# A change to a kernel

A Trainium2 kernel in raw Bass for eight cores. Each change is traced through the code before it is run; then its result is given, and at the end why.

## The inputs

From the reference program:

~~~python
kernel_name = 'mk_seq_postln_d1_jaxref_1024_eec7fc'
def setup_inputs(seed: int = 0):
    np.random.seed(seed)
    _w = jnp.asarray
    def _L0_attn_setup():
        import jax, jax.numpy as jnp
        import numpy as np
        B, T, C = (2, 2048, 1024)
        N_HEAD = 16
        HEAD_DIM = C // N_HEAD
        ATTN_MODE = 'local'
        LOCAL_ATTN_CTX = 256
        def build_mask(n, attn_mode, local_attn_ctx):
            i = jnp.arange(n)[:, None]
            j = jnp.arange(n)[None, :]
            causal = j <= i
            if attn_mode == 'all':
                return causal
            if attn_mode == 'local':
                return causal & (j >= i - local_attn_ctx)
            if attn_mode == 'strided':
                return causal & (j % local_attn_ctx == 0)
            raise ValueError(attn_mode)
        key = jax.random.key(seed)
        k1, k2, k3 = jax.random.split(key, 3)
        s = 0.02
        return {'x': jax.random.normal(k1, (B, T, C), dtype=jnp.float32), 'W_attn': jax.random.normal(k2, (C, 3 * C), dtype=jnp.float32) * s, 'b_attn': jnp.zeros((3 * C,), dtype=jnp.float32), 'W_proj': jax.random.normal(k3, (C, C), dtype=jnp.float32) * s, 'b_proj': jnp.zeros((C,), dtype=jnp.float32)}
    _L0_attn_in = _L0_attn_setup()
    def _L0_ffn_setup():
        import jax, jax.numpy as jnp
        import numpy as np
        LN_EPS = 1e-12
        key = jax.random.key(seed)
        ks = jax.random.split(key, 8)
        B, S, H, I, E = (4, 2048, 1024, 4096, 8)
        sH = 1.0 / np.sqrt(H)
        sI = 1.0 / np.sqrt(I)
        return {'hidden_states': jax.random.normal(ks[0], (B, S, H), dtype=jnp.float32), 'Wr': jax.random.uniform(ks[1], (E, H), jnp.float32, -sH, sH), 'W1': jax.random.uniform(ks[2], (E, H, I), jnp.float32, -sH, sH), 'b1': jax.random.uniform(ks[3], (E, I), jnp.float32, -sH, sH), 'Wo': jax.random.uniform(ks[4], (I, H), jnp.float32, -sI, sI), 'bo': jax.random.uniform(ks[5], (H,), jnp.float32, -sI, sI), 'gamma': jnp.ones((H,), jnp.float32), 'beta': jnp.zeros((H,), jnp.float32)}
    _L0_ffn_in = _L0_ffn_setup()
    _d = {
        "L0_attn_x": _L0_attn_in["x"],
        "L0_attn_W_attn": _L0_attn_in["W_attn"],
        "L0_attn_b_attn": _L0_attn_in["b_attn"],
        "L0_attn_W_proj": _L0_attn_in["W_proj"],
        "L0_attn_b_proj": _L0_attn_in["b_proj"],
        "L0_ffn_Wr": _L0_ffn_in["Wr"],
        "L0_ffn_W1": _L0_ffn_in["W1"],
        "L0_ffn_b1": _L0_ffn_in["b1"],
        "L0_ffn_Wo": _L0_ffn_in["Wo"],
        "L0_ffn_bo": _L0_ffn_in["bo"],
        "L0_ffn_gamma": _L0_ffn_in["gamma"],
        "L0_ffn_beta": _L0_ffn_in["beta"],
    }
    _x0 = _d["L0_attn_x"]
    _d["L0_attn_x"] = jax.random.normal(jax.random.fold_in(jax.random.key(seed), 1), (2, 8192, 1024), dtype=_x0.dtype)
    del _x0
    return _d
~~~

## The kernel

This version passes the check below. Parts that the changes do not touch are left out, as marked.

~~~python
import numpy as np
import ml_dtypes
from contextlib import ExitStack
import concourse.bass as bass
import concourse.mybir as mybir
from concourse.bass import IndirectOffsetOnAxis
from concourse.bass_utils import run_bass_kernel_spmd
F32 = mybir.dt.float32
BF16 = mybir.dt.bfloat16
U32 = mybir.dt.uint32
I32 = mybir.dt.int32
AF = mybir.ActivationFunctionType
ALU = mybir.AluOpType
AX = mybir.AxisListType
NCORES = 8
B, T, C = 2, 8192, 1024
TCORE = 2048
HALO = 256
NTT = 16
NTQ = 18
NH, HD = 16, 64
W3 = 384
FF = 4096
NE = 8
NP = 23
NJ = 24
BANK = 32768
BIG = 65536.0
NKC = 8
NEG = -1.0e30
NSL = 8
EPS1 = 1e-5
EPS2 = 1e-12
CHUNKS = [list(range(4 * c2, min(4 * c2 + 4, NTQ))) for c2 in range(5)]
def qtiles(ch):
    return [2, 3] if ch == 0 else CHUNKS[ch]
def build_program():
    nc = bass.Bass("TRN2", target_bir_lowering=False)
    d_x = nc.dram_tensor("x_ext", [NTQ * 128, C], F32, kind="ExternalInput").ap()
    d_wa = nc.dram_tensor("w_attn", [C, 3 * C], F32, kind="ExternalInput").ap()
    d_ba = nc.dram_tensor("b_attn", [3 * C], F32, kind="ExternalInput").ap()
    d_wp = nc.dram_tensor("w_proj", [C, C], F32, kind="ExternalInput").ap()
    d_bp = nc.dram_tensor("b_proj", [C], F32, kind="ExternalInput").ap()
    d_wrt = nc.dram_tensor("wr_t", [C, NE], F32, kind="ExternalInput").ap()
    d_w = nc.dram_tensor("w_all", [NE + 1, 8, 128, 4096], F32, kind="ExternalInput").ap()
    d_b1 = nc.dram_tensor("b1_rows", [NE, 4, 128, 1024], F32, kind="ExternalInput").ap()
    d_bo = nc.dram_tensor("bo", [C], F32, kind="ExternalInput").ap()
    d_gam = nc.dram_tensor("gamma", [C], F32, kind="ExternalInput").ap()
    d_bet = nc.dram_tensor("beta", [C], F32, kind="ExternalInput").ap()
    d_msk = nc.dram_tensor("masks", [3, 128, W3], F32, kind="ExternalInput").ap()
    d_out = nc.dram_tensor("out", [TCORE, C], F32, kind="ExternalOutput").ap()
    d_x1 = nc.dram_tensor("x1_scratch", [TCORE, C], F32, kind="Internal").ap()
    d_idx = nc.dram_tensor("idx_scratch", [TCORE], F32, kind="Internal").ap()
    d_wb = nc.dram_tensor("w_bf", [NE + 1, 8, 128, 4096], BF16, kind="Internal").ap()
    d_xg = nc.dram_tensor("xg_scratch", [NP * 128, C], BF16, kind="Internal").ap()
    d_h = nc.dram_tensor("h_scratch", [NP * 128, FF], BF16, kind="Internal").ap()
# ... lines 57 to 60 left out
    row_f32 = np.concatenate([
        np.arange(NE), 128 * np.arange(1, 16), np.tril(np.ones((NE, NE))).reshape(-1),
        np.arange(NJ), 128 * np.arange(8)]).astype(np.float32)
    lane_f32 = (np.arange(128) + BIG).astype(np.float32)[:, None]
    cst = nc.inline_tensor(np.concatenate([np.tile(row_f32[None, :], (128, 1)), lane_f32], 1),
                           "cst_f32").ap()
    ident_f32 = nc.inline_tensor(np.eye(128, dtype=np.float32), "ident_f32").ap()
    st = ExitStack()
    sb = lambda name, shape, dt: st.enter_context(nc.sbuf_tensor(name, shape, dt))
    sem = lambda name: st.enter_context(nc.semaphore(name))
# ... lines 71 to 74 left out
    t_wrt = sb("wrt", [128, NKC * NE], F32)
# ... lines 76 to 84 left out
    q_wb = sem("q_wb")
# ... lines 86 to 115 left out
    SETUP = 16 * 11
    GSETUP = 16 * 5
    WSEM = 16 * NKC
    a_st = ExitStack()
    asb = lambda name, shape, dt: a_st.enter_context(nc.sbuf_tensor(name, shape, dt))
# ... lines 121 to 148 left out
    aps = lambda name, shape, dt: a_st.enter_context(nc.psum_tensor(name, shape, dt))
# ... lines 150 to 154 left out
    def row(sl):
        return stream[:, (sl % NSL) * C:(sl % NSL + 1) * C]
    def bcast_src(dap, off, n):
        return bass.AP(dap.tensor, off, [[0, 128], [1, n]])
    def n_x(tq):
        return 16 * (tq // 6 + 1)
    def n_group(tt, g):
        return 4 * tt + g + 1
    def n_head(tt, g, h):
        return 16 * tt + 4 * g + h + 1
    def n_trb(tt, g, sub):
        return 9 * tt + 2 * g + sub + 1
# ... lines 167 to 171 left out
        for kc in range(NKC):
# ... lines 173 to 192 left out
    def attn_gpsimd(e):
# ... lines 194 to 197 left out
        for q_w, off in ((q_wk, C), (q_wv, 2 * C), (q_wq, 0)):
# ... lines 199 to 201 left out
        for kc in range(NKC):
            e.dma_start(t_wpb[:, kc * C:(kc + 1) * C],
                        d_wp[kc * 128:(kc + 1) * 128, :]).then_inc(q_wsetup, 16)
        for x in range(NE + 1):
            for c in range(8):
                e.dma_start(d_wb[x, c].rearrange("p (k i) -> (p k) i", i=2048),
                            d_w[x, c].rearrange("p (k i) -> (p k) i", i=2048)).then_inc(q_wb, 16)
# ... lines 209 to 213 left out
        e.wait_ge(q_wb, 16 * 8 * (NE + 1))
    def attn_scalar(e):
        e.wait_ge(q_setup, SETUP)
        for ch, tiles in enumerate(CHUNKS):
            wc = len(tiles) * 128
            qoff = 256 if ch == 0 else 0
            for tq in tiles:
                e.wait_ge(q_x[tq % 6], n_x(tq))
                if tq >= 2:
                    e.wait_ge(s_trp, tq - 1)
                e.copy(t_xc[:, (tq % 2) * C:(tq % 2 + 1) * C], row(tq)).then_inc(s_cast, 1)
            s0 = tiles[0] % NSL
            for fc in range(NKC):
                if fc % 4 == 0:
                    e.wait_ge(s_kmm, NKC * ch + fc + 4)
                kdst = (t_kring[:].rearrange("p (s c) -> p s c", s=NSL)
                        [:, s0:s0 + len(tiles), fc * 128:(fc + 1) * 128])
                ksrc = p_sc4[fc % 4][:, 0:wc].rearrange("p (t c) -> p t c", c=128)
                e.activation(kdst, ksrc, AF.Identity,
                             bias=t_bqk[:, 8 + fc:9 + fc]).then_inc(s_kev, 1)
            e.wait_ge(s_bqs, 1)
            for fc in range(NKC):
                if fc % 4 == 0:
                    e.wait_ge(s_qmm, NKC * ch + fc + 4)
                e.activation(t_q4[:, fc * 512 + qoff:fc * 512 + wc],
                             p_sc4[fc % 4][:, qoff:wc], AF.Identity, scale=0.125,
                             bias=t_bqs[:, fc:fc + 1]).then_inc(s_qev, 1)
            for tq in qtiles(ch):
                tt = tq - 2
                for g in range(4):
                    e.wait_ge(s_mask, n_head(tt, g, 3))
                    if n_group(tt, g) > 2:
                        e.wait_ge(s_red, n_group(tt, g) - 2)
                        e.wait_ge(s_pt, 2 * (n_group(tt, g) - 2))
                    e.activation(t_prob[:, (g % 2) * 4 * W3:(g % 2 + 1) * 4 * W3],
                                 t_scf[:], AF.Exp).then_inc(s_exp, 1)
                e.wait_ge(s_ln, 8 * tt + 7)
                e.activation(t_stat[:, 4:5], t_stat[:, 3:4], AF.Ln).then_inc(s_rs, 1)
                e.wait_ge(s_rs, 2 * tt + 1)
                e.activation(t_stat[:, 5:6], t_stat[:, 4:5], AF.Exp,
                             scale=-0.5).then_inc(s_rs, 1)
# ... lines 255 to 387 left out
        for kc in range(NKC):
# ... lines 389 to 503 left out
    cursor = [18944]
    def at(name, shape, dt):
        t = nc.alloc_sbuf_tensor_at(name, shape, dt, offset=cursor[0])
        cursor[0] += -(-shape[1] * (2 if dt == BF16 else 4) // 32) * 32
        return t
    t_cst = at("cst", [128, 120], F32)
    t_ustr = at("ustrict", [128, 128], BF16)
    t_ones = at("ones", [128, 128], BF16)
    t_bo = at("bo_bc", [128, C], F32)
    t_gam = at("gam_bc", [128, C], F32)
    t_bet = at("bet_bc", [128, C], F32)
# ... lines 515 to 518 left out
    k_row = t_cst[:, 111:119]
    k_p = t_cst[:, 119:120]
    t_xg = at("xg", [128, 2 * C], BF16)
    t_xgT = at("xgT", [128, 2 * C], BF16)
# ... lines 523 to 535 left out
    t_pr = at("pr", [128, NJ * NE], F32)
    t_ej = at("ej", [128, NJ], F32)
    t_chg = at("chg", [128, NJ], F32)
    t_wr = at("wrow", [128, NJ], F32)
    t_br = at("brow", [128, NJ], F32)
    t_miss = at("miss", [128, NJ], F32)
    t_wi = at("wi", [128, 8 * NP], I32)
    t_bi = at("bi", [128, 4 * NP], I32)
    t_hst = at("hst", [128, 2 * FF], BF16)
    t_stat2 = at("stat2", [128, 2 * 32], F32)
    t_wo = at("wo", [128, BANK], BF16)
    first = cursor[0]
    t_bank = at("bank", [128, BANK], BF16)
    t_b1 = at("b1row", [128, FF], F32)
    cursor[0] = first
    t_hg = at("hg", [128, 2 * FF], BF16)
    t_hT = at("hT", [128, 2 * FF], BF16)
# ... lines 553 to 558 left out
    ps_st = ExitStack()
    p2 = [ps_st.enter_context(nc.psum_tensor(f"p2_{i}", [128, 1024], F32)) for i in range(4)]
    p_h = [p2[i][:] for i in range(3)]
    p_t = p2[3][:, 0:512].bitcast(BF16)
# ... lines 563 to 566 left out
    q_vec = sem("q_vec")
    q_idl = sem("q_idl")
    q_xb = [sem(f"q_xb{i}") for i in range(8)]
    q_sc = [sem(f"q_sc{i}") for i in range(8)]
    q_w = [sem(f"q_w{i}") for i in range(8)]
    q_b = [sem(f"q_b{c}") for c in range(4)]
    q_w0 = [sem(f"q_w0_{i}") for i in range(8)]
    q_b0 = [sem(f"q_b0_{c}") for c in range(4)]
    q_wo = sem("q_wo")
    q_gx = [sem("q_gx0"), sem("q_gx1")]
    q_hs = [sem("q_hs0"), sem("q_hs1")]
# ... lines 578 to 583 left out
    s_tb = sem("s_tb")
    s_xt = sem("s_xt")
    s_xe = sem("s_xe")
    s_hm = sem("s_hm")
    s_bias = sem("s_bias")
    s_gel = sem("s_gel")
# ... lines 590 to 598 left out
    NTAB = 18
    def run(i):
        return t_bank[:, i * 4096:(i + 1) * 4096]
    def b1(c):
        return t_b1[:, c * 1024:(c + 1) * 1024]
    def je(ap):
        return ap.rearrange("p (j e) -> p j e", e=NE)
    def je_row(ap):
        return ap.rearrange("p e -> p () e").broadcast_to([128, NJ, NE])
    def je_col(ap):
        return ap.rearrange("p j -> p j ()").broadcast_to([128, NJ, NE])
    def ffn_sync(e):
        e.dma_start(t_idx[:], bass.AP(d_idx.tensor, 0, [[1, 128], [128, NTT]]),
                    allow_slow_non_contiguous=True).then_inc(q_idl, 16)
        for i in range(8):
            e.dma_start(run(i), d_wb[0, i]).then_inc(q_w0[i], 16)
            if i % 2 == 1:
                e.dma_start(b1(i // 2), d_b1[0, i // 2]).then_inc(q_b0[i // 2], 16)
        for j in range(NP):
            if j >= 2:
                e.wait_ge(s_xt, j - 1)
            else:
                for t in range(8):
                    e.wait_ge(q_sc[t], 32)
            e.dma_start(t_xg[:, (j % 2) * C:(j % 2 + 1) * C],
                        d_xg[j * 128:(j + 1) * 128, :]).then_inc(q_gx[j % 2], 16)
            if j == 4:
                for i in range(8):
                    e.dma_start(t_wo[:, i * 4096:(i + 1) * 4096],
                                d_wb[NE, i]).then_inc(q_wo, 16)
            if j >= 1:
                e.wait_ge(s_gel, 4 * j)
                e.dma_start(d_h[(j - 1) * 128:j * 128, :],
                            t_hst[:, ((j - 1) % 2) * FF:((j - 1) % 2 + 1) * FF]
                            ).then_inc(q_hs[(j - 1) % 2], 16)
        e.wait_ge(s_gel, 4 * NP)
        e.dma_start(d_h[(NP - 1) * 128:NP * 128, :], t_hst[:, 0:FF]).then_inc(q_hs[0], 16)
        e.wait_ge(s_hm, 8 * NP)
        e.wait_ge(s_bias, 4 * NP)
        for tt in range(NTT):
            if tt >= 2:
                e.wait_ge(s_xa, 2 * tt - 2)
            e.dma_start(t_x1[:, (tt % 2) * C:(tt % 2 + 1) * C],
                        d_x1[tt * 128:(tt + 1) * 128, :]).then_inc(q_x1[tt % 2], 16)
            if tt >= 1:
                e.wait_ge(s_of, tt)
                e.dma_start(d_out[(tt - 1) * 128:tt * 128, :],
                            t_o[:, ((tt - 1) % 2) * C:((tt - 1) % 2 + 1) * C]
                            ).then_inc(q_o[(tt - 1) % 2], 16)
        e.wait_ge(s_of, NTT)
        e.dma_start(d_out[(NTT - 1) * 128:NTT * 128, :], t_o[:, C:2 * C]).then_inc(q_o[1], 16)
        e.wait_ge(q_o[0], 16 * 8)
        e.wait_ge(q_o[1], 16 * 8)
    def bound(e, name, top):
        r = e.alloc_register(name)
        e.reg_mov(r, top)
        return e.snap(r)
    def ffn_gpsimd(e):
        h_top = bound(e, "h_top", NP * 128 - 1)
        w_top = bound(e, "w_top", NE * 1024 - 1)
        b_top = bound(e, "b_top", NE * 512 - 1)
        for t in range(8):
            e.dma_start(t_hst[:, t * C:(t + 1) * C],
                        d_x1[t * 128:(t + 1) * 128, :]).then_inc(q_xb[t], 16)
        for t in range(NTT):
            if t == 0:
                e.wait_ge(s_tb, 10)
            e.wait_ge(q_xb[t % 8], 16 * (t // 8 + 1))
            e.indirect_dma_start(
                d_xg, IndirectOffsetOnAxis(ap=t_sloti[:, t:t + 1], axis=0),
                t_hst[:, (t % 8) * C:(t % 8 + 1) * C], None,
                bounds_check=h_top, oob_is_err=False).then_inc(q_sc[t % 8], 16)
            if t < 8:
                e.wait_ge(q_sc[t], 16)
                e.dma_start(t_hst[:, t * C:(t + 1) * C],
                            d_x1[(t + 8) * 128:(t + 9) * 128, :]).then_inc(q_xb[t], 16)
        e.wait_ge(s_tb, NTAB)
        w_rows = d_wb.rearrange("e i p k -> (e i p) k")
        b_rows = d_b1.rearrange("e c p k -> (e c p) k")
        for j in range(NP - 1):
            for i in range(8):
                e.wait_ge(s_hm, 8 * j + i + 1)
                e.indirect_dma_start(
                    run(i), None, w_rows,
                    IndirectOffsetOnAxis(ap=t_wi[:, i * NP + j:i * NP + j + 1], axis=0),
                    bounds_check=w_top, oob_is_err=False).then_inc(q_w[i], 16)
                if i % 2 == 1:
                    c = i // 2
                    e.wait_ge(s_bias, 4 * j + c + 1)
                    e.indirect_dma_start(
                        b1(c), None, b_rows,
                        IndirectOffsetOnAxis(ap=t_bi[:, c * NP + j:c * NP + j + 1], axis=0),
                        bounds_check=b_top, oob_is_err=False).then_inc(q_b[c], 16)
        e.wait_ge(s_hm, 8 * NP)
        e.wait_ge(s_bias, 4 * NP)
        e.wait_ge(q_vec, 16 * 3)
        e.wait_ge(q_hs[0], 16 * 12)
        e.wait_ge(q_hs[1], 16 * 11)
        for tt in range(-1, NTT):
            k = tt + 1
            if k < NTT:
                if k >= 2:
                    e.wait_ge(s_ht, 4 * (k - 1))
                e.indirect_dma_start(
                    t_hg[:, (k % 2) * FF:(k % 2 + 1) * FF], None,
                    d_h, IndirectOffsetOnAxis(ap=t_sloti[:, k:k + 1], axis=0),
                    bounds_check=h_top, oob_is_err=False).then_inc(q_hg[k % 2], 16)
            if tt < 0:
                continue
            x0 = (tt % 2) * C
            e.wait_ge(q_x1[tt % 2], 16 * (tt // 2 + 1))
            if tt >= 2:
                e.wait_ge(s_v, 11 * (tt - 1))
            e.tensor_tensor(t_xbo[:, x0:x0 + C], t_x1[:, x0:x0 + C], t_bo[:],
                            op=ALU.add).then_inc(s_xa, 1)
            e.tensor_tensor(t_xbe[:, x0:x0 + C], t_x1[:, x0:x0 + C], t_bet[:],
                            op=ALU.add).then_inc(s_xa, 1)
    def ffn_tensor(e):
        e.wait_ge(q_cst, 16 * 4)
        e.wait_ge(s_oh, 2)
        e.matmul(p_rank[:, 0:17 * NE], t_ustr[:], t_oh[:], start=True, stop=False)
        for t in range(NTT):
            nb = 16 - t
            mm = e.matmul(p_rank[:, (t + 1) * NE:17 * NE].rearrange("p (b e) -> p b e", e=NE),
                          t_ones[:],
                          t_oh[:, t * NE:(t + 1) * NE].rearrange("p e -> p () e")
                          .broadcast_to([128, nb, NE]),
                          start=False, stop=(t == NTT - 1))
        mm.then_inc(s_rkm, 1)
        e.wait_ge(q_gx[0], 16)
        ffn_transpose(e, 0)
        for j in range(NP):
            e.wait_ge(s_xe, j + 1)
            for c in range(4):
                g = 4 * j + c
                if g >= 3:
                    e.wait_ge(s_gel, g - 2)
                for half in range(2):
                    i = 2 * c + half
                    if j == 0:
                        e.wait_ge(q_w0[i], 16)
                    else:
                        e.wait_ge(q_w[i], 16 * j)
                    for kc in range(NKC):
                        mm = e.matmul(
                            p_h[g % 3][:, half * 512:(half + 1) * 512],
                            t_xgT[:, (j % 2) * C + kc * 128:(j % 2) * C + (kc + 1) * 128],
                            t_bank[:, i * 4096 + kc * 512:i * 4096 + (kc + 1) * 512],
                            start=(kc == 0), stop=(kc == NKC - 1))
                    mm.then_inc(s_hm, 1)
                if c == 1 and j + 1 < NP:
                    e.wait_ge(q_gx[(j + 1) % 2], 16 * ((j + 1) // 2 + 1))
                    ffn_transpose(e, j + 1)
        e.wait_ge(q_wo, 16 * 8)
        e.wait_ge(s_gel, 4 * NP)
        e.wait_ge(s_xe, NP)
        ffn_h_transpose(e, 0)
        for tt in range(NTT):
            if tt + 1 < NTT:
                ffn_h_transpose(e, tt + 1)
            for i in range(4):
                e.wait_ge(s_he[i], tt + 1)
            if tt >= 2:
                e.wait_ge(s_v, 11 * (tt - 2) + 1)
            for half in range(2):
                for ic in range(32):
                    mm = e.matmul(p_y[tt % 2][:, half * 512:(half + 1) * 512],
                                  t_hT[:, (tt % 2) * FF + ic * 128:(tt % 2) * FF + (ic + 1) * 128],
                                  t_wo[:, ic * 1024 + half * 512:ic * 1024 + (half + 1) * 512],
                                  start=(ic == 0), stop=(ic == 31))
            mm.then_inc(s_ym, 1)
    def ffn_transpose(e, j):
        if j >= 1:
            e.wait_ge(s_xe, j)
        for kc in range(NKC):
            mm = e.transpose(p_t[:, kc * 128:(kc + 1) * 128],
                             t_xg[:, (j % 2) * C + kc * 128:(j % 2) * C + (kc + 1) * 128],
                             t_identb[:])
        mm.then_inc(s_xt, 1)
    def ffn_h_transpose(e, tt):
        e.wait_ge(q_hg[tt % 2], 16 * (tt // 2 + 1))
        for i in range(4):
            if tt >= 1:
                e.wait_ge(s_he[i], tt)
            for kc in range(NKC):
                c0 = (tt % 2) * FF + i * 1024 + kc * 128
                mm = e.transpose(p_ht[i][:, kc * 128:(kc + 1) * 128], t_hg[:, c0:c0 + 128],
                                 t_identb[:])
            mm.then_inc(s_ht, 1)
    def ffn_scalar(e):
# ... lines 789 to 792 left out
        e.dma_start(t_bo[:], bcast_src(d_bo, 0, C)).then_inc(q_vec, 16)
        e.dma_start(t_gam[:], bcast_src(d_gam, 0, C)).then_inc(q_vec, 16)
        e.dma_start(t_bet[:], bcast_src(d_bet, 0, C)).then_inc(q_vec, 16)
        e.wait_ge(s_xt, 1)
        e.copy(t_xgT[:, 0:C], p_t).then_inc(s_xe, 1)
        for j in range(NP):
            for c in range(4):
                g = 4 * j + c
                if c == 2 and j + 1 < NP:
                    k = j + 1
                    e.wait_ge(s_xt, k + 1)
                    if k >= 2:
                        e.wait_ge(s_hm, 8 * (k - 1))
                    e.copy(t_xgT[:, (k % 2) * C:(k % 2 + 1) * C], p_t).then_inc(s_xe, 1)
                e.wait_ge(s_bias, g + 1)
                if c == 0 and j >= 2:
                    e.wait_ge(q_hs[j % 2], 16 * (j // 2))
                h0 = (j % 2) * FF + c * 1024
                e.activation(t_hst[:, h0:h0 + 1024], p_h[g % 3], AF.Gelu).then_inc(s_gel, 1)
# ... lines 812 to 841 left out
    def ffn_vector(e):
# ... lines 843 to 857 left out
        for j in range(NP):
            for c in range(4):
                g = 4 * j + c
                if j == 0:
                    e.wait_ge(q_b0[c], 16)
                else:
                    e.wait_ge(q_b[c], 16 * j)
                e.wait_ge(s_hm, 8 * j + 2 * c + 2)
                e.tensor_tensor(p_h[g % 3], p_h[g % 3], b1(c), op=ALU.add).then_inc(s_bias, 1)
        e.wait_ge(q_vec, 16 * 3)
        for i in range(2, 4):
            e.wait_ge(s_ht, i + 1)
# ... lines 870 to 912 left out
    def ffn_tables(e):
# ... lines 914 to 950 left out
        e.tensor_tensor(t_chg[:, 0:NP], t_ej[:, 1:NJ], t_ej[:, 0:NP],
                        op=ALU.subtract).then_inc(s_tb, 1)
        e.wait_ge(s_tb, 13)
        e.tensor_scalar(t_miss[:, 0:NP], t_chg[:, 0:NP], -BIG, k_p, op0=ALU.mult,
                        op1=ALU.add).then_inc(s_tb, 1)
        e.wait_ge(s_tb, 14)
        e.scalar_tensor_tensor(t_wr[:, 0:NP], t_ej[:, 1:NJ], 1024.0, t_miss[:, 0:NP],
                               op0=ALU.mult, op1=ALU.add).then_inc(s_tb, 1)
        e.scalar_tensor_tensor(t_br[:, 0:NP], t_ej[:, 1:NJ], 512.0, t_miss[:, 0:NP],
                               op0=ALU.mult, op1=ALU.add).then_inc(s_tb, 1)
        e.wait_ge(s_tb, 16)
        e.tensor_tensor(t_wi[:].rearrange("p (i j) -> p i j", j=NP),
                        t_wr[:, 0:NP].rearrange("p j -> p () j").broadcast_to([128, 8, NP]),
                        k_row.rearrange("p i -> p i ()").broadcast_to([128, 8, NP]),
                        op=ALU.add).then_inc(s_tb, 1)
        e.tensor_tensor(t_bi[:].rearrange("p (i j) -> p i j", j=NP),
                        t_br[:, 0:NP].rearrange("p j -> p () j").broadcast_to([128, 4, NP]),
                        k_row[:, 0:4].rearrange("p i -> p i ()").broadcast_to([128, 4, NP]),
                        op=ALU.add).then_inc(s_tb, 1)
        e.wait_ge(s_tb, NTAB)
    with nc.Block() as block:
        block.sync(ffn_sync)
# ... lines 973 to 979 left out
_NC_CACHE = {}
def _get_nc():
    if "nc" not in _NC_CACHE:
        _NC_CACHE["nc"] = build_program()
    return _NC_CACHE["nc"]
def _build_masks(seq0):
    p = np.arange(128)[:, None]
    f = np.arange(W3)[None, :]
    out = np.zeros((3, 128, W3), dtype=np.float32)
    for v in range(3):
        tt = v if v < 2 else 2
        allowed = (f >= p) & (f <= p + 256)
        if v < 2:
            kseq = seq0 - 256 + tt * 128 + f
            allowed = allowed & (kseq >= 0)
        out[v] = np.where(allowed, 0.0, NEG)
    return out
def kernel(L0_attn_x, L0_attn_W_attn, L0_attn_b_attn, L0_attn_W_proj, L0_attn_b_proj,
# ... lines 998 to 1004 left out
    wrt = np.ascontiguousarray(np.asarray(L0_ffn_Wr, dtype=np.float32).T)
    w_all = np.empty((NE + 1, 8, 128, 4096), dtype=np.float32)
    w_all[:NE] = (np.asarray(L0_ffn_W1, dtype=np.float32).reshape(NE, 8, 128, 8, 512)
                  .transpose(0, 3, 2, 1, 4).reshape(NE, 8, 128, 4096))
    w_all[NE] = (np.asarray(L0_ffn_Wo, dtype=np.float32).reshape(8, 4, 128, 1024)
                 .transpose(0, 2, 1, 3).reshape(8, 128, 4096))
    b1 = np.repeat(np.asarray(L0_ffn_b1, dtype=np.float32).reshape(NE, 4, 1, 1024), 128, axis=2)
    bo = np.ascontiguousarray(np.asarray(L0_ffn_bo, dtype=np.float32))
    gam = np.ascontiguousarray(np.asarray(L0_ffn_gamma, dtype=np.float32))
    bet = np.ascontiguousarray(np.asarray(L0_ffn_beta, dtype=np.float32))
    in_maps = []
    for c in range(NCORES):
# ... lines 1017 to 1023 left out
        in_maps.append({
            "x_ext": xe, "w_attn": wa, "b_attn": ba, "w_proj": wp, "b_proj": bp,
            "wr_t": wrt, "w_all": w_all, "b1_rows": b1, "bo": bo, "gamma": gam,
# ... lines 1027 to 1033 left out
~~~

## The check

Each version is built for the chip and then run in the instruction-level simulator with its race detector on. The run must end, and the outputs must be finite and agree with the reference within bounds. A version can fail by a data race, a semaphore race, a deadlock, NaN or inf, wrong values, a read of memory that it has not written, or a refusal by the build. The simulator fills memory that was never written with NaN and refuses most reads of bytes that still belong to an earlier tile.

## Change 1, to the kernel above

~~~diff
--- before.py
+++ after.py
@@ -9,6 +9,7 @@
 BF16 = mybir.dt.bfloat16
 U32 = mybir.dt.uint32
 I32 = mybir.dt.int32
+U8 = mybir.dt.uint8
 AF = mybir.ActivationFunctionType
 ALU = mybir.AluOpType
 AX = mybir.AxisListType
@@ -25,7 +26,12 @@
 NP = 23
 NJ = 24
 BANK = 32768
-BIG = 65536.0
+RING = 98304
+REGION = 8192
+NREG = 12
+NTAB = 14
+NHS = 4
+NXG = 3
 NKC = 8
 NEG = -1.0e30
 NSL = 8
@@ -43,7 +49,7 @@
     d_bp = nc.dram_tensor("b_proj", [C], F32, kind="ExternalInput").ap()
     d_wrt = nc.dram_tensor("wr_t", [C, NE], F32, kind="ExternalInput").ap()
     d_w = nc.dram_tensor("w_all", [NE + 1, 8, 128, 4096], F32, kind="ExternalInput").ap()
-    d_b1 = nc.dram_tensor("b1_rows", [NE, 4, 128, 1024], F32, kind="ExternalInput").ap()
+    d_b1 = nc.dram_tensor("b1", [NE, FF], F32, kind="ExternalInput").ap()
     d_bo = nc.dram_tensor("bo", [C], F32, kind="ExternalInput").ap()
     d_gam = nc.dram_tensor("gamma", [C], F32, kind="ExternalInput").ap()
     d_bet = nc.dram_tensor("beta", [C], F32, kind="ExternalInput").ap()
@@ -51,7 +57,6 @@
     d_out = nc.dram_tensor("out", [TCORE, C], F32, kind="ExternalOutput").ap()
     d_x1 = nc.dram_tensor("x1_scratch", [TCORE, C], F32, kind="Internal").ap()
     d_idx = nc.dram_tensor("idx_scratch", [TCORE], F32, kind="Internal").ap()
-    d_wb = nc.dram_tensor("w_bf", [NE + 1, 8, 128, 4096], BF16, kind="Internal").ap()
     d_xg = nc.dram_tensor("xg_scratch", [NP * 128, C], BF16, kind="Internal").ap()
     d_h = nc.dram_tensor("h_scratch", [NP * 128, FF], BF16, kind="Internal").ap()
     ident_bf = nc.inline_tensor(np.eye(128, dtype=ml_dtypes.bfloat16), "ident_bf").ap()
@@ -60,10 +65,8 @@
     ones_bf = nc.inline_tensor(np.ones((128, 128), dtype=ml_dtypes.bfloat16), "ones_bf").ap()
     row_f32 = np.concatenate([
         np.arange(NE), 128 * np.arange(1, 16), np.tril(np.ones((NE, NE))).reshape(-1),
-        np.arange(NJ), 128 * np.arange(8)]).astype(np.float32)
-    lane_f32 = (np.arange(128) + BIG).astype(np.float32)[:, None]
-    cst = nc.inline_tensor(np.concatenate([np.tile(row_f32[None, :], (128, 1)), lane_f32], 1),
-                           "cst_f32").ap()
+        np.arange(NJ)]).astype(np.float32)
+    cst = nc.inline_tensor(np.tile(row_f32[None, :], (128, 1)), "cst_f32").ap()
     ident_f32 = nc.inline_tensor(np.eye(128, dtype=np.float32), "ident_f32").ap()
     st = ExitStack()
     sb = lambda name, shape, dt: st.enter_context(nc.sbuf_tensor(name, shape, dt))
@@ -82,7 +85,6 @@
     q_x = [sem(f"q_x{i}") for i in range(6)]
     q_spill = sem("q_spill")
     q_idx = sem("q_idx")
-    q_wb = sem("q_wb")
     s_bqs = sem("s_bqs")
     s_cast = sem("s_cast")
     s_trp = sem("s_trp")
@@ -202,16 +204,11 @@
         for kc in range(NKC):
             e.dma_start(t_wpb[:, kc * C:(kc + 1) * C],
                         d_wp[kc * 128:(kc + 1) * 128, :]).then_inc(q_wsetup, 16)
-        for x in range(NE + 1):
-            for c in range(8):
-                e.dma_start(d_wb[x, c].rearrange("p (k i) -> (p k) i", i=2048),
-                            d_w[x, c].rearrange("p (k i) -> (p k) i", i=2048)).then_inc(q_wb, 16)
         e.memset(t_zero[:], 0.0).then_inc(s_zero, 1)
         e.wait_ge(s_zero, 1)
         for j in range(NP):
             e.dma_start(d_xg[j * 128:(j + 1) * 128, :], t_zero[:]).then_inc(q_zero, 16)
         e.wait_ge(q_zero, 16 * NP)
-        e.wait_ge(q_wb, 16 * 8 * (NE + 1))
     def attn_scalar(e):
         e.wait_ge(q_setup, SETUP)
         for ch, tiles in enumerate(CHUNKS):
@@ -506,20 +503,13 @@
         t = nc.alloc_sbuf_tensor_at(name, shape, dt, offset=cursor[0])
         cursor[0] += -(-shape[1] * (2 if dt == BF16 else 4) // 32) * 32
         return t
-    t_cst = at("cst", [128, 120], F32)
+    t_cst = at("cst", [128, 111], F32)
     t_ustr = at("ustrict", [128, 128], BF16)
     t_ones = at("ones", [128, 128], BF16)
-    t_bo = at("bo_bc", [128, C], F32)
-    t_gam = at("gam_bc", [128, C], F32)
-    t_bet = at("bet_bc", [128, C], F32)
     k_iota = t_cst[:, 0:8]
     k_128 = t_cst[:, 8:23]
     k_tri = t_cst[:, 23:87]
     k_j = t_cst[:, 87:111]
-    k_row = t_cst[:, 111:119]
-    k_p = t_cst[:, 119:120]
-    t_xg = at("xg", [128, 2 * C], BF16)
-    t_xgT = at("xgT", [128, 2 * C], BF16)
     t_idx = at("idx", [128, NTT], F32)
     t_oh = at("oh", [128, 17 * NE], BF16)
     t_ohr = at("ohr", [128, NTT * NE], F32)
@@ -533,48 +523,52 @@
     t_slotf = at("slotf", [128, NTT], F32)
     t_sloti = at("sloti", [128, NTT], I32)
     t_cmp = at("cmp", [128, NJ * NE], F32)
-    t_pr = at("pr", [128, NJ * NE], F32)
     t_ej = at("ej", [128, NJ], F32)
-    t_chg = at("chg", [128, NJ], F32)
-    t_wr = at("wrow", [128, NJ], F32)
-    t_br = at("brow", [128, NJ], F32)
-    t_miss = at("miss", [128, NJ], F32)
-    t_wi = at("wi", [128, 8 * NP], I32)
-    t_bi = at("bi", [128, 4 * NP], I32)
-    t_hst = at("hst", [128, 2 * FF], BF16)
+    t_wofs = at("wofs", [128, NJ], I32)
+    t_bofs = at("bofs", [128, NJ], I32)
     t_stat2 = at("stat2", [128, 2 * 32], F32)
-    t_wo = at("wo", [128, BANK], BF16)
-    first = cursor[0]
-    t_bank = at("bank", [128, BANK], BF16)
-    t_b1 = at("b1row", [128, FF], F32)
-    cursor[0] = first
-    t_hg = at("hg", [128, 2 * FF], BF16)
-    t_hT = at("hT", [128, 2 * FF], BF16)
+    t_hst = at("hst", [128, NHS * 512], BF16)
+    t_xg = at("xg", [128, NXG * C], BF16)
+    p2_first = cursor[0]
+    t_xgT = at("xgT", [128, NP * C], BF16)
+    b1_at = cursor[0]
+    assert b1_at + NE * 2048 <= RING
+    cursor[0] = p2_first
+    t_bo = at("bo_bc", [128, C], F32)
+    t_gam = at("gam_bc", [128, C], F32)
+    t_bet = at("bet_bc", [128, C], F32)
     t_x1 = at("x1", [128, 2 * C], F32)
     t_xbo = at("xbo", [128, 2 * C], F32)
     t_xbe = at("xbe", [128, 2 * C], F32)
     t_z = at("z", [128, 2 * C], F32)
     t_u = at("u", [128, 2 * C], F32)
     t_o = at("o", [128, 2 * C], F32)
+    assert cursor[0] <= RING
+    cursor[0] = RING
+    t_hg = at("hg", [128, 2 * FF], BF16)
+    t_hT = at("hT", [128, 2 * FF], BF16)
+    t_wo = at("wo", [128, BANK], BF16)
+    cursor[0] = RING + 8 * REGION
+    t_x1b = at("x1b", [128, NTT * C], BF16)
+    ring = nc.alloc_sbuf_tensor_at("ring", [128, NREG * REGION], U8, offset=RING)
+    t_b1 = nc.alloc_sbuf_tensor_at("b1_all", [128, NE * 2048], U8, offset=b1_at)
     ps_st = ExitStack()
     p2 = [ps_st.enter_context(nc.psum_tensor(f"p2_{i}", [128, 1024], F32)) for i in range(4)]
-    p_h = [p2[i][:] for i in range(3)]
-    p_t = p2[3][:, 0:512].bitcast(BF16)
+    p_h = [p2[i // 2][:, (i % 2) * 512:(i % 2 + 1) * 512] for i in range(6)]
+    p_t = [p2[3][:, i * 512:(i + 1) * 512].bitcast(BF16) for i in range(2)]
     p_rank = p2[3][:, 512:1024]
     p_y = [p2[i][:] for i in range(2)]
     p_ht = [p2[2 + i // 2][:, (i % 2) * 512:(i % 2 + 1) * 512].bitcast(BF16) for i in range(4)]
     q_cst = sem("q_cst")
     q_vec = sem("q_vec")
     q_idl = sem("q_idl")
-    q_xb = [sem(f"q_xb{i}") for i in range(8)]
-    q_sc = [sem(f"q_sc{i}") for i in range(8)]
-    q_w = [sem(f"q_w{i}") for i in range(8)]
-    q_b = [sem(f"q_b{c}") for c in range(4)]
-    q_w0 = [sem(f"q_w0_{i}") for i in range(8)]
-    q_b0 = [sem(f"q_b0_{c}") for c in range(4)]
+    q_xb = sem("q_xb")
+    q_sc = sem("q_sc")
+    q_w = [sem(f"q_w{i}") for i in range(2 * NE)]
+    q_b = [sem(f"q_b{i}") for i in range(NE)]
     q_wo = sem("q_wo")
-    q_gx = [sem("q_gx0"), sem("q_gx1")]
-    q_hs = [sem("q_hs0"), sem("q_hs1")]
+    q_gx = [sem(f"q_gx{i}") for i in range(NXG)]
+    q_hs = [sem(f"q_hs{i}") for i in range(NHS)]
     q_hg = [sem("q_hg0"), sem("q_hg1")]
     q_x1 = [sem("q_x1_0"), sem("q_x1_1")]
     q_o = [sem("q_o0"), sem("q_o1")]
@@ -596,45 +590,44 @@
     s_u2 = sem("s_u2")
     s_of = sem("s_of")
     s_rstd = sem("s_rstd")
-    NTAB = 18
-    def run(i):
-        return t_bank[:, i * 4096:(i + 1) * 4096]
-    def b1(c):
-        return t_b1[:, c * 1024:(c + 1) * 1024]
+    NG = 8 * NP
+    def region(n):
+        r0 = (n % NREG) * REGION
+        return ring[:, r0:r0 + REGION].bitcast(BF16)
+    def b1(x):
+        return t_b1[:, x * 2048:(x + 1) * 2048].bitcast(F32)
     def je(ap):
         return ap.rearrange("p (j e) -> p j e", e=NE)
     def je_row(ap):
         return ap.rearrange("p e -> p () e").broadcast_to([128, NJ, NE])
     def je_col(ap):
         return ap.rearrange("p j -> p j ()").broadcast_to([128, NJ, NE])
+    def n_hs(g):
+        return 16 * (g // NHS + 1)
     def ffn_sync(e):
         e.dma_start(t_idx[:], bass.AP(d_idx.tensor, 0, [[1, 128], [128, NTT]]),
                     allow_slow_non_contiguous=True).then_inc(q_idl, 16)
-        for i in range(8):
-            e.dma_start(run(i), d_wb[0, i]).then_inc(q_w0[i], 16)
-            if i % 2 == 1:
-                e.dma_start(b1(i // 2), d_b1[0, i // 2]).then_inc(q_b0[i // 2], 16)
+        for x in range(NE):
+            e.dma_start(b1(x), bcast_src(d_b1, x * FF, 512)).then_inc(q_b[x], 16)
         for j in range(NP):
-            if j >= 2:
-                e.wait_ge(s_xt, j - 1)
-            else:
-                for t in range(8):
-                    e.wait_ge(q_sc[t], 32)
-            e.dma_start(t_xg[:, (j % 2) * C:(j % 2 + 1) * C],
-                        d_xg[j * 128:(j + 1) * 128, :]).then_inc(q_gx[j % 2], 16)
-            if j == 4:
-                for i in range(8):
-                    e.dma_start(t_wo[:, i * 4096:(i + 1) * 4096],
-                                d_wb[NE, i]).then_inc(q_wo, 16)
-            if j >= 1:
-                e.wait_ge(s_gel, 4 * j)
-                e.dma_start(d_h[(j - 1) * 128:j * 128, :],
-                            t_hst[:, ((j - 1) % 2) * FF:((j - 1) % 2 + 1) * FF]
-                            ).then_inc(q_hs[(j - 1) % 2], 16)
-        e.wait_ge(s_gel, 4 * NP)
-        e.dma_start(d_h[(NP - 1) * 128:NP * 128, :], t_hst[:, 0:FF]).then_inc(q_hs[0], 16)
-        e.wait_ge(s_hm, 8 * NP)
-        e.wait_ge(s_bias, 4 * NP)
+            if j == 0:
+                e.wait_ge(q_sc, 16 * NTT)
+            if j >= NXG:
+                e.wait_ge(s_xt, j - NXG + 1)
+            e.dma_start(t_xg[:, (j % NXG) * C:(j % NXG + 1) * C],
+                        d_xg[j * 128:(j + 1) * 128, :]).then_inc(q_gx[j % NXG], 16)
+        for c in range(8):
+            for j in range(15, NP):
+                if c < 7:
+                    x = j - 15
+                    e.wait_ge(s_bias, NP * c + j + 1)
+                    e.dma_start(b1(x), bcast_src(d_b1, x * FF + (c + 1) * 512, 512)
+                                ).then_inc(q_b[x], 16)
+        e.wait_ge(s_hm, NG)
+        e.dma_start(t_bo[:], bcast_src(d_bo, 0, C)).then_inc(q_vec, 16)
+        e.dma_start(t_gam[:], bcast_src(d_gam, 0, C)).then_inc(q_vec, 16)
+        e.dma_start(t_bet[:], bcast_src(d_bet, 0, C)).then_inc(q_vec, 16)
+        e.wait_ge(s_bias, NG)
         for tt in range(NTT):
             if tt >= 2:
                 e.wait_ge(s_xa, 2 * tt - 2)
@@ -655,45 +648,31 @@
         return e.snap(r)
     def ffn_gpsimd(e):
         h_top = bound(e, "h_top", NP * 128 - 1)
-        w_top = bound(e, "w_top", NE * 1024 - 1)
-        b_top = bound(e, "b_top", NE * 512 - 1)
-        for t in range(8):
-            e.dma_start(t_hst[:, t * C:(t + 1) * C],
-                        d_x1[t * 128:(t + 1) * 128, :]).then_inc(q_xb[t], 16)
         for t in range(NTT):
-            if t == 0:
-                e.wait_ge(s_tb, 10)
-            e.wait_ge(q_xb[t % 8], 16 * (t // 8 + 1))
+            e.dma_start(t_x1b[:, t * C:(t + 1) * C],
+                        d_x1[t * 128:(t + 1) * 128, :]).then_inc(q_xb, 16)
+        for x in range(NE):
+            ffn_load(e, 0, x)
+        e.wait_ge(s_tb, 10)
+        e.wait_ge(q_xb, 16 * NTT)
+        for t in range(NTT):
             e.indirect_dma_start(
                 d_xg, IndirectOffsetOnAxis(ap=t_sloti[:, t:t + 1], axis=0),
-                t_hst[:, (t % 8) * C:(t % 8 + 1) * C], None,
-                bounds_check=h_top, oob_is_err=False).then_inc(q_sc[t % 8], 16)
-            if t < 8:
-                e.wait_ge(q_sc[t], 16)
-                e.dma_start(t_hst[:, t * C:(t + 1) * C],
-                            d_x1[(t + 8) * 128:(t + 9) * 128, :]).then_inc(q_xb[t], 16)
-        e.wait_ge(s_tb, NTAB)
-        w_rows = d_wb.rearrange("e i p k -> (e i p) k")
-        b_rows = d_b1.rearrange("e c p k -> (e c p) k")
-        for j in range(NP - 1):
-            for i in range(8):
-                e.wait_ge(s_hm, 8 * j + i + 1)
-                e.indirect_dma_start(
-                    run(i), None, w_rows,
-                    IndirectOffsetOnAxis(ap=t_wi[:, i * NP + j:i * NP + j + 1], axis=0),
-                    bounds_check=w_top, oob_is_err=False).then_inc(q_w[i], 16)
-                if i % 2 == 1:
-                    c = i // 2
-                    e.wait_ge(s_bias, 4 * j + c + 1)
-                    e.indirect_dma_start(
-                        b1(c), None, b_rows,
-                        IndirectOffsetOnAxis(ap=t_bi[:, c * NP + j:c * NP + j + 1], axis=0),
-                        bounds_check=b_top, oob_is_err=False).then_inc(q_b[c], 16)
-        e.wait_ge(s_hm, 8 * NP)
-        e.wait_ge(s_bias, 4 * NP)
-        e.wait_ge(q_vec, 16 * 3)
-        e.wait_ge(q_hs[0], 16 * 12)
-        e.wait_ge(q_hs[1], 16 * 11)
+                t_x1b[:, t * C:(t + 1) * C], None,
+                bounds_check=h_top, oob_is_err=False).then_inc(q_sc, 16)
+        e.wait_ge(q_sc, 16 * NTT)
+        for n in range(NE, 8 * NE):
+            if n >= NREG:
+                e.wait_ge(s_hm, NP * ((n - NREG) // NE) + 16 + (n - NREG) % NE)
+            ffn_load(e, n // NE, n % NE)
+        for i in range(8):
+            n = 8 * NE + i
+            e.wait_ge(s_hm, NP * ((n - NREG) // NE) + 16 + (n - NREG) % NE)
+            e.dma_start(t_wo[:, i * 4096:(i + 1) * 4096].rearrange("p (k i) -> p k i", i=2048),
+                        d_w[NE, i].rearrange("p (k i) -> p k i", i=2048)).then_inc(q_wo, 16)
+        e.wait_ge(s_hm, NG)
+        for i in range(NHS):
+            e.wait_ge(q_hs[i], n_hs(NG - NHS + i))
         for tt in range(-1, NTT):
             k = tt + 1
             if k < NTT:
@@ -704,6 +683,7 @@
                     d_h, IndirectOffsetOnAxis(ap=t_sloti[:, k:k + 1], axis=0),
                     bounds_check=h_top, oob_is_err=False).then_inc(q_hg[k % 2], 16)
             if tt < 0:
+                e.wait_ge(q_vec, 16 * 3)
                 continue
             x0 = (tt % 2) * C
             e.wait_ge(q_x1[tt % 2], 16 * (tt // 2 + 1))
@@ -713,6 +693,10 @@
                             op=ALU.add).then_inc(s_xa, 1)
             e.tensor_tensor(t_xbe[:, x0:x0 + C], t_x1[:, x0:x0 + C], t_bet[:],
                             op=ALU.add).then_inc(s_xa, 1)
+    def ffn_load(e, c, x):
+        e.dma_start(region(NE * c + x).rearrange("p (k i) -> p k i", i=2048),
+                    d_w[x, c].rearrange("p (k i) -> p k i", i=2048)
+                    ).then_inc(q_w[(c % 2) * NE + x], 16)
     def ffn_tensor(e):
         e.wait_ge(q_cst, 16 * 4)
         e.wait_ge(s_oh, 2)
@@ -725,33 +709,43 @@
                           .broadcast_to([128, nb, NE]),
                           start=False, stop=(t == NTT - 1))
         mm.then_inc(s_rkm, 1)
-        e.wait_ge(q_gx[0], 16)
-        ffn_transpose(e, 0)
-        for j in range(NP):
-            e.wait_ge(s_xe, j + 1)
-            for c in range(4):
-                g = 4 * j + c
-                if g >= 3:
-                    e.wait_ge(s_gel, g - 2)
-                for half in range(2):
-                    i = 2 * c + half
+        slot_ofs = [e.alloc_register(f"w_slot{j}") for j in range(NP)]
+        addr = e.alloc_register("w_addr")
+        back = e.alloc_register("w_wrap")
+        at_addr = bass.RuntimeValue.of_register_unchecked(
+            addr, min_val=RING, max_val=RING + NREG * REGION - 1024, out_of_modulus=1024)
+        e.wait_ge(s_tb, NTAB)
+        for c in range(8):
+            first = (NE * c) % NREG
+            for j in range(NP):
+                g = NP * c + j
+                if c == 0:
                     if j == 0:
-                        e.wait_ge(q_w0[i], 16)
-                    else:
-                        e.wait_ge(q_w[i], 16 * j)
-                    for kc in range(NKC):
-                        mm = e.matmul(
-                            p_h[g % 3][:, half * 512:(half + 1) * 512],
-                            t_xgT[:, (j % 2) * C + kc * 128:(j % 2) * C + (kc + 1) * 128],
-                            t_bank[:, i * 4096 + kc * 512:i * 4096 + (kc + 1) * 512],
-                            start=(kc == 0), stop=(kc == NKC - 1))
-                    mm.then_inc(s_hm, 1)
-                if c == 1 and j + 1 < NP:
-                    e.wait_ge(q_gx[(j + 1) % 2], 16 * ((j + 1) // 2 + 1))
-                    ffn_transpose(e, j + 1)
+                        ffn_transpose(e, 0)
+                    if j + 1 < NP:
+                        ffn_transpose(e, j + 1)
+                    e.reg_load(slot_ofs[j], t_wofs[0:1, j:j + 1])
+                    e.wait_ge(s_xe, j + 1)
+                if j < NE:
+                    e.wait_ge(q_w[(c % 2) * NE + j], 16 * (c // 2 + 1))
+                if g >= 6:
+                    e.wait_ge(s_gel, g - 5)
+                if first + NE <= NREG:
+                    e.reg_add(addr, slot_ofs[j], RING + first * REGION)
+                else:
+                    e.reg_alu(back, slot_ofs[j], (NREG - first) * REGION, ALU.is_ge)
+                    e.reg_alu(back, back, -NREG * REGION, ALU.mult)
+                    e.reg_add(addr, slot_ofs[j], RING + first * REGION)
+                    e.reg_add(addr, addr, back)
+                for kc in range(NKC):
+                    if kc > 0:
+                        e.reg_add(addr, addr, 1024)
+                    mm = e.matmul(p_h[g % 6], t_xgT[:, j * C + kc * 128:j * C + (kc + 1) * 128],
+                                  ring[:, bass.ds(at_addr - RING, 1024)].bitcast(BF16),
+                                  start=(kc == 0), stop=(kc == NKC - 1))
+                mm.then_inc(s_hm, 1)
         e.wait_ge(q_wo, 16 * 8)
-        e.wait_ge(s_gel, 4 * NP)
-        e.wait_ge(s_xe, NP)
+        e.wait_ge(s_gel, NG)
         ffn_h_transpose(e, 0)
         for tt in range(NTT):
             if tt + 1 < NTT:
@@ -768,11 +762,12 @@
                                   start=(ic == 0), stop=(ic == 31))
             mm.then_inc(s_ym, 1)
     def ffn_transpose(e, j):
-        if j >= 1:
-            e.wait_ge(s_xe, j)
+        e.wait_ge(q_gx[j % NXG], 16 * (j // NXG + 1))
+        if j >= 2:
+            e.wait_ge(s_xe, j - 1)
         for kc in range(NKC):
-            mm = e.transpose(p_t[:, kc * 128:(kc + 1) * 128],
-                             t_xg[:, (j % 2) * C + kc * 128:(j % 2) * C + (kc + 1) * 128],
+            mm = e.transpose(p_t[j % 2][:, kc * 128:(kc + 1) * 128],
+                             t_xg[:, (j % NXG) * C + kc * 128:(j % NXG) * C + (kc + 1) * 128],
                              t_identb[:])
         mm.then_inc(s_xt, 1)
     def ffn_h_transpose(e, tt):
@@ -790,25 +785,20 @@
         e.dma_start(t_identb[:], ident_bf).then_inc(q_cst, 16)
         e.dma_start(t_ustr[:], ustrict_bf).then_inc(q_cst, 16)
         e.dma_start(t_ones[:], ones_bf).then_inc(q_cst, 16)
-        e.dma_start(t_bo[:], bcast_src(d_bo, 0, C)).then_inc(q_vec, 16)
-        e.dma_start(t_gam[:], bcast_src(d_gam, 0, C)).then_inc(q_vec, 16)
-        e.dma_start(t_bet[:], bcast_src(d_bet, 0, C)).then_inc(q_vec, 16)
-        e.wait_ge(s_xt, 1)
-        e.copy(t_xgT[:, 0:C], p_t).then_inc(s_xe, 1)
-        for j in range(NP):
-            for c in range(4):
-                g = 4 * j + c
-                if c == 2 and j + 1 < NP:
-                    k = j + 1
-                    e.wait_ge(s_xt, k + 1)
-                    if k >= 2:
-                        e.wait_ge(s_hm, 8 * (k - 1))
-                    e.copy(t_xgT[:, (k % 2) * C:(k % 2 + 1) * C], p_t).then_inc(s_xe, 1)
+        ffn_evict(e, 0)
+        for c in range(8):
+            for j in range(NP):
+                g = NP * c + j
+                if c == 0 and j + 1 < NP:
+                    ffn_evict(e, j + 1)
                 e.wait_ge(s_bias, g + 1)
-                if c == 0 and j >= 2:
-                    e.wait_ge(q_hs[j % 2], 16 * (j // 2))
-                h0 = (j % 2) * FF + c * 1024
-                e.activation(t_hst[:, h0:h0 + 1024], p_h[g % 3], AF.Gelu).then_inc(s_gel, 1)
+                if g >= NHS:
+                    e.wait_ge(q_hs[g % NHS], n_hs(g - NHS))
+                h0 = (g % NHS) * 512
+                e.activation(t_hst[:, h0:h0 + 512], p_h[g % 6], AF.Gelu).then_inc(s_gel, 1)
+                e.wait_ge(s_gel, g + 1)
+                e.dma_start(d_h[j * 128:(j + 1) * 128, c * 512:(c + 1) * 512],
+                            t_hst[:, h0:h0 + 512]).then_inc(q_hs[g % NHS], 16)
         for i in range(2):
             e.wait_ge(s_ht, i + 1)
             e.copy(t_hT[:, i * 1024:(i + 1) * 1024], p_ht[i]).then_inc(s_he[i], 1)
@@ -839,6 +829,9 @@
                 e.wait_ge(q_o[tt % 2], 16 * (tt // 2))
             e.activation(t_o[:, x0:x0 + C], t_z[:, x0:x0 + C], AF.Identity,
                          bias=sc[:, 31:32], scale=sc[:, 30:31]).then_inc(s_of, 1)
+    def ffn_evict(e, j):
+        e.wait_ge(s_xt, j + 1)
+        e.copy(t_xgT[:, j * C:(j + 1) * C], p_t[j % 2]).then_inc(s_xe, 1)
     def ffn_vector(e):
         e.memset(t_oh[:, 16 * NE:17 * NE], 0.0).then_inc(s_oh, 1)
         e.wait_ge(q_cst, 16 * 4)
@@ -855,15 +848,22 @@
         e.reduce_sum(t_rank[:].rearrange("p t -> p t ()"),
                      t_ohr[:].rearrange("p (t e) -> p t e", e=NE), axis=AX.X).then_inc(s_rk, 1)
         ffn_tables(e)
-        for j in range(NP):
-            for c in range(4):
-                g = 4 * j + c
-                if j == 0:
-                    e.wait_ge(q_b0[c], 16)
-                else:
-                    e.wait_ge(q_b[c], 16 * j)
-                e.wait_ge(s_hm, 8 * j + 2 * c + 2)
-                e.tensor_tensor(p_h[g % 3], p_h[g % 3], b1(c), op=ALU.add).then_inc(s_bias, 1)
+        slot_ofs = [e.alloc_register(f"b_slot{j}") for j in range(NP)]
+        addr = e.alloc_register("b_addr")
+        at_addr = bass.RuntimeValue.of_register_unchecked(
+            addr, min_val=b1_at, max_val=b1_at + 7 * 2048, out_of_modulus=64)
+        for c in range(8):
+            for j in range(NP):
+                g = NP * c + j
+                if c == 0:
+                    e.reg_load(slot_ofs[j], t_bofs[0:1, j:j + 1])
+                if j < NE:
+                    e.wait_ge(q_b[j], 16 * (c + 1))
+                e.wait_ge(s_hm, g + 1)
+                e.reg_add(addr, slot_ofs[j], b1_at)
+                e.tensor_tensor(p_h[g % 6], p_h[g % 6],
+                                t_b1[:, bass.ds(at_addr - b1_at, 2048)].bitcast(F32),
+                                op=ALU.add).then_inc(s_bias, 1)
         e.wait_ge(q_vec, 16 * 3)
         for i in range(2, 4):
             e.wait_ge(s_ht, i + 1)
@@ -948,25 +948,10 @@
         e.wait_ge(s_tb, 11)
         e.reduce_sum(t_ej[:].rearrange("p j -> p j ()"), je(t_cmp[:]), axis=AX.X).then_inc(s_tb, 1)
         e.wait_ge(s_tb, 12)
-        e.tensor_tensor(t_chg[:, 0:NP], t_ej[:, 1:NJ], t_ej[:, 0:NP],
-                        op=ALU.subtract).then_inc(s_tb, 1)
-        e.wait_ge(s_tb, 13)
-        e.tensor_scalar(t_miss[:, 0:NP], t_chg[:, 0:NP], -BIG, k_p, op0=ALU.mult,
-                        op1=ALU.add).then_inc(s_tb, 1)
-        e.wait_ge(s_tb, 14)
-        e.scalar_tensor_tensor(t_wr[:, 0:NP], t_ej[:, 1:NJ], 1024.0, t_miss[:, 0:NP],
-                               op0=ALU.mult, op1=ALU.add).then_inc(s_tb, 1)
-        e.scalar_tensor_tensor(t_br[:, 0:NP], t_ej[:, 1:NJ], 512.0, t_miss[:, 0:NP],
-                               op0=ALU.mult, op1=ALU.add).then_inc(s_tb, 1)
-        e.wait_ge(s_tb, 16)
-        e.tensor_tensor(t_wi[:].rearrange("p (i j) -> p i j", j=NP),
-                        t_wr[:, 0:NP].rearrange("p j -> p () j").broadcast_to([128, 8, NP]),
-                        k_row.rearrange("p i -> p i ()").broadcast_to([128, 8, NP]),
-                        op=ALU.add).then_inc(s_tb, 1)
-        e.tensor_tensor(t_bi[:].rearrange("p (i j) -> p i j", j=NP),
-                        t_br[:, 0:NP].rearrange("p j -> p () j").broadcast_to([128, 4, NP]),
-                        k_row[:, 0:4].rearrange("p i -> p i ()").broadcast_to([128, 4, NP]),
-                        op=ALU.add).then_inc(s_tb, 1)
+        e.tensor_scalar(t_wofs[:], t_ej[:], 7.0, REGION, op0=ALU.min,
+                        op1=ALU.mult).then_inc(s_tb, 1)
+        e.tensor_scalar(t_bofs[:], t_ej[:], 7.0, 2048.0, op0=ALU.min,
+                        op1=ALU.mult).then_inc(s_tb, 1)
         e.wait_ge(s_tb, NTAB)
     with nc.Block() as block:
         block.sync(ffn_sync)
@@ -1008,7 +993,7 @@
                   .transpose(0, 3, 2, 1, 4).reshape(NE, 8, 128, 4096))
     w_all[NE] = (np.asarray(L0_ffn_Wo, dtype=np.float32).reshape(8, 4, 128, 1024)
                  .transpose(0, 2, 1, 3).reshape(8, 128, 4096))
-    b1 = np.repeat(np.asarray(L0_ffn_b1, dtype=np.float32).reshape(NE, 4, 1, 1024), 128, axis=2)
+    b1 = np.ascontiguousarray(np.asarray(L0_ffn_b1, dtype=np.float32))
     bo = np.ascontiguousarray(np.asarray(L0_ffn_bo, dtype=np.float32))
     gam = np.ascontiguousarray(np.asarray(L0_ffn_gamma, dtype=np.float32))
     bet = np.ascontiguousarray(np.asarray(L0_ffn_beta, dtype=np.float32))
@@ -1023,7 +1008,7 @@
             xe[:] = x[base - HALO:base + TCORE]
         in_maps.append({
             "x_ext": xe, "w_attn": wa, "b_attn": ba, "w_proj": wp, "b_proj": bp,
-            "wr_t": wrt, "w_all": w_all, "b1_rows": b1, "bo": bo, "gamma": gam,
+            "wr_t": wrt, "w_all": w_all, "b1": b1, "bo": bo, "gamma": gam,
             "beta": bet, "masks": _build_masks(seq0),
         })
     nc = _get_nc()
~~~

### Trace

1. The hunks, in order.
 - Constants: `BIG` goes; `RING`, `REGION`, `NREG`, `NTAB=14`, `NHS=4`, `NXG=3` and `U8` come.
 - DRAM: `d_b1` becomes [8, 4096], `d_wb` is gone, and the constant row shrinks from 120 to 111.
 - Phase 1: the bf16 weight copies and `q_wb` are removed.
 - SBUF: `t_xgT` holds all 23 tiles, `ring` has 12 regions of 8 KiB at 98304, `t_b1` holds 8×2 KiB, and phase-2 tensors are overlaid.
 - PSUM: `p_h` is six banks; `p_t` is the two banks of `p2[3]`, the second shared with `p_rank`.
 - Semaphores `q_xb`, `q_sc`, `q_w`, `q_b`, `q_gx`, `q_hs` are regrouped.
 - `ffn_sync`, `ffn_gpsimd`, `ffn_tensor`, `ffn_scalar`, `ffn_vector`: chunk c is now outer and tile j inner, with weights addressed by registers.
 - `ffn_tables`: two offset tables replace the index tables. Host: `b1` is unreplicated.

2. Constants. `k_iota` 8, `k_128` 15, `k_tri` 64, `k_j` 24 sum to 111, the new `t_cst` width. `BIG`, `k_row` and `k_p` have no remaining printed use. `t_pr` is deleted, and no removed printed line used it; the middle of `ffn_tables` is left out, so a use there cannot be seen.

3. Upper SBUF. `ring` covers 98304 to 98304+98304 = 196608. `t_hg` and `t_hT` take 32768 bytes (regions 0 to 3), and `t_wo` takes 65536 (regions 4 to 11), ending at 196608. `t_x1b` starts at region 8 and takes 32768, also ending at 196608. The Trainium skill's SBUF page leaves about 208 KiB usable, 212992 bytes, so this fits.

4. Lower SBUF. From 18944: cst 448, ustr 256, ones 256, idx 64, oh 288, ohr 512 give 20768. Seven lines are left out. Then slotf, sloti, cmp 768, ej, wofs, bofs, stat2 256, hst 4096, xg 6144 add 11680, so `p2_first` is 32448 plus the unseen lines. `t_xgT` 47104 and `t_b1` 16384 give 95936 plus unseen, against 98304. The margin is 2368 bytes for seven routing tables; the rows they would combine are at most 512 bytes each where the printed tables show their scale. The total cannot be closed exactly. The exact `b1_at` modulo 64 is likewise unknown, while cursor steps are multiples of 32 and `out_of_modulus=64` is declared on an unchecked value.

5. Tables. `s_tb` is 12 after `t_ej`; two `tensor_scalar` operations make 14 = `NTAB`. The old column j used `t_ej[:, 1:NJ]` for the next tile, so `t_ej[j]` is tile j's expert. `min 7` clamps trailing empty tiles. The tensor queue waits `s_tb` 14 and the vector queue ends `ffn_tables` on it, so both `reg_load`s follow their writes.

6. Can tile j need an expert that has not arrived? `if j < NE` waits only `q_w[(c%2)*8+j]`. When all eight experts are non-empty, tile j's expert is at most j, so its wait has already passed. Empty experts would break this. Input is random, with 2048 tokens per core and 8 symmetric router rows, about 256 tokens each, so emptiness is not expected. The tile count is at most 16+7 = 23.

7. Can a region be overwritten early? Expert x is last used at tile at most 22-(7-x) = 15+x, as later experts each take a tile. Load n waits `s_hm >= NP*((n-12)//8)+16+(n-12)%8`.
 - n=12: 16, meaning chunk 0 tile 15 finished, which frees region 0 (expert 0).
 - n=20: n-12=8, wait 23+16 = 39, chunk 1 tile 15 finished, region 8.
 - n=63: n-12=51, chunk 6 expert 3, wait 138+19 = 157, tile 18.
 - `t_wo` i=0: n=64, region 4, wait 138+20 = 158; the previous owner is n=52. i=7: region 11, n=59, chunk 7 expert 3, wait 161+19 = 180.
 Every count agrees with the last possible reader.

8. First fill of the ring. Chunk 0 loads regions 0 to 7 beside `t_x1b` in 8 to 11. `e.wait_ge(q_sc, 16 * NTT)` precedes n=8, so all scatters have read `t_x1b`. `q_xb` and `q_sc` are shared by 16 DMAs, but each is waited only at its total 256. The skill's warning about two DMAs sharing one semaphore concerns partial counts; a total needs every increment.

9. `q_w` sharing: n and n+16 increment one semaphore. Load n+16 waits for `s_hm` of n+4, which lies at tile 16 or later of chunk c or in chunk c+1; the tensor queue passed the wait for n at tile x before that. One load per semaphore is in flight.

10. Register address. `first` runs 0, 8, 4, 0, 8, 4, 0, 8. At first=8, expert 3 (24576 < 32768) gives `RING+11*8192`; expert 4 gives `back` = -98304 and region 0, where load 12 went. `addr` steps 1024 per kc, 512 bf16 columns, matching host layout [e, c, p, kc, 512]. Is the value stale after rewriting? A register value goes stale when an expression over it is cached. Here the tensor's base is RING and the slice starts at `at_addr - RING`, so the address is the register itself, and `b1_at` is built likewise. No printed line shows the folding; if it is not folded, wrong weights are read.

11. Transposes and eviction. Tensor j=0 transposes 0 and 1, then waits `s_xe` 1. Scalar evicts 0, then 1, before waiting for bias 1. At tensor j=1, transpose 2 needs `s_xe` 1 and the matmul needs 2: both are met without gelu 0. At j=2, evict 2 comes after gelu 0, whose matmul has run. At j=21, transpose 22 needs `s_xe` 21. No cycle. `p_t[1]` over `p_rank`: the tensor waits `s_tb` 14 first, and the tables depend on the vector's rank read.

12. `t_xg` slots: load 3 waits `s_xt` 1, load 22 waits 20, which is transpose 19 in slot 1, the same slot as 22. `q_gx` waits are 16*(j//3+1), 128 for j=22. Correct.

13. `p_h`: g=6 waits `s_gel` 1; g=183 waits 178, gelu 177, the same bank 3. Each 512-column fp32 output is one bank, so `start=True` clears no other group. Bias reads one PSUM input and one SBUF input, legal on VectorE.

14. `t_b1`: chunk c+1 for expert x is issued at `s_bias` 23c+16+x, after its last tile 15+x, and the vector waits `q_b[j]` 16*(c+1). For c=6, x=7: 161. The sync loop reaches this after its 23 tile loads, which need only `s_xt` 20. No deadlock.

15. `t_hst`: four slots; gelu g waits `n_hs(g-4)`, then the store waits `s_gel` g+1 on the same queue. The gather waits `n_hs(180+i)` = 736 on all four, so all `d_h` stores landed.

16. Overlay in phase 2. `t_bo`, `t_gam`, `t_bet` take the first 12288 bytes of `t_xgT`, after `s_hm` 184. `t_x1` follows `s_bias` 184. `t_u` and `t_o` reach `t_b1`; they depend on `s_ym`, and the tensor waited `s_gel` 184, after every bias read. `t_hg` follows `s_hm` 184. GpSimd and the vector wait `q_vec` 48. The dropped `s_xe` NP wait is covered by the chunk-0 waits up to 23.

17. Operand rules: the fp32 to bf16 casts (`ffn_load`, `t_x1b`, `t_wo`) are all issued from GpSimd, which the skill's DMA page requires for a cast. Sync and scalar DMAs keep their dtype. Tensor uses 25 registers and vector 24 named ones; the skill does not give the limit.

18. Weighing. Every traced semaphore count meets its last reader, and the overlays and casts hold. The riskiest new access is the matmul's read of `ring` through `at_addr`, closed by the `q_w` wait at j < 8 and the load's `s_hm` wait, given non-empty experts. What remains open is builder behaviour: register folding, `b1_at` modulo 64, the register limit, the unseen 2368-byte margin, and `t_pr`. No printed line leads to a failure, so a pass is forecast.

Verdict before the run: it passes the check (chance of passing: 74 in 100).

### Result

The version passed the check. It also gave the right result on a Trainium2 chip.

## Why change 1 passed

A near version failed with a semaphore race:

~~~text
SemaphoreRace: PE (I-11383) waits for semaphore $149 q_w0 >= 32, which can be met by Pool (I-8050) (incremented it to 32) and also by Pool (I-8063) (incremented it to 48): on hardware the wait may pass after either.
~~~

From that version to this one:

~~~diff
--- before.py
+++ after.py
@@ -565,5 +565,5 @@
     q_xb = sem("q_xb")
     q_sc = sem("q_sc")
-    q_w = [sem(f"q_w{i}") for i in range(NE)]
+    q_w = [sem(f"q_w{i}") for i in range(2 * NE)]
     q_b = [sem(f"q_b{i}") for i in range(NE)]
     q_wo = sem("q_wo")
@@ -696,5 +696,6 @@
     def ffn_load(e, c, x):
         e.dma_start(region(NE * c + x).rearrange("p (k i) -> p k i", i=2048),
-                    d_w[x, c].rearrange("p (k i) -> p k i", i=2048)).then_inc(q_w[x], 16)
+                    d_w[x, c].rearrange("p (k i) -> p k i", i=2048)
+                    ).then_inc(q_w[(c % 2) * NE + x], 16)
     def ffn_tensor(e):
         e.wait_ge(q_cst, 16 * 4)
@@ -727,5 +728,5 @@
                     e.wait_ge(s_xe, j + 1)
                 if j < NE:
-                    e.wait_ge(q_w[j], 16 * (c + 1))
+                    e.wait_ge(q_w[(c % 2) * NE + j], 16 * (c // 2 + 1))
                 if g >= 6:
                     e.wait_ge(s_gel, g - 5)
~~~

The easiest place to break is the count on the weight semaphores. With `NREG = 12` regions and eight loads per chunk, GpSimd runs ahead: load 16 (chunk 2, expert 0) waits only for `s_hm` 0+16+4 = 20, that is chunk 0 tile 19. The tensor queue waits for expert 0's chunk 1 load at the first tile of chunk 1, after 23 groups.

In the near version loads 0, 8 and 16 all raised `q_w[x]`, and that wait was `16 * (c + 1)` = 32. Load 8 makes 32 and load 16 may already make 48. The message names that case: PE's `q_w0 >= 32` can be met by I-8050 (to 32) and I-8063 (to 48). The message gives the rule: one wait that two increments can meet. The Trainium skill's DMA page gives the harm: partial increments of a later DMA can fill an earlier one's count.

Here `q_w[(c % 2) * NE + x]` puts loads 0 and 16 on one semaphore and 8 and 24 on another. Load 24 waits for `s_hm` 23+16+4 = 43, chunk 1 tile 19, long after the tensor queue passed `16 * (c // 2 + 1)` for load 8 at chunk 1 tile 0. So each wait has one possible last increment.

The trace in hindsight. The forecast was right. Step 9 decided it: load n+16 waits for the last use of load n+4, and the tensor queue passed the wait for load n before that. Step 14 says the tile loads "need only `s_xt` 20"; they also need `q_sc` 256 before the first load, through `e.wait_ge(q_sc, 16 * NTT)`. That adds no cycle. The result settles the open doubts of steps 2, 4, 10 and 17 on `t_pr`, the 2368-byte margin, the register address and the register count; of the 64-byte modulus it shows only that the declared value did no harm. Steps 2 and 4 rested on left-out lines. Step 6 rested on a guess about the data, that no expert is empty, and its sentence "Empty experts would break this" is not supported. The lines that count tiles are left out, and the printed ones point the other way. The 15 thresholds `128 * np.arange(1, 16)` fit a count of one tile plus one for each threshold passed, which gives an empty expert one tile. The kernel before the change also loads expert 0 for tile 0 and serves only expert steps of 0 or 1, since a step of 2 makes its row index negative. With at least one tile per expert, steps 6 and 7 hold whatever the data; no run with an empty expert is shown.

To carry over. When a ring of DMA loads runs ahead of its consumer, list for each semaphore wait every load that may have been issued by then. If a later load on the same semaphore can be among them, and its increment is not ordered after the increments that the wait counts, the count no longer identifies the load waited for.
